# Preparation phase: new scratch layout, a four-bank job pipeline through the ring, and early issue of the first step's loads

A Trainium2 kernel in raw Bass, reviewed for correctness before it was run.

## The reference

~~~python
import numpy as np
import jax
import jax.numpy as jnp
def _softmax(x, axis=-1):
    return jax.nn.softmax(x, axis=axis)
def _gelu(x):
    return jax.nn.gelu(x, approximate=True)
def _silu(x):
    return jax.nn.silu(x)
def _sigmoid(x):
    return jax.nn.sigmoid(x)
def _layernorm(x, axis=-1, eps=1e-05):
    m = jnp.mean(x, axis=axis, keepdims=True)
    v = jnp.var(x, axis=axis, keepdims=True)
    return (x - m) / jnp.sqrt(v + eps)
def _scatter_add(tgt, idx, src, axis=0):
    return tgt.at[idx].add(src)
def _segment_sum(src, seg, n):
    return jax.ops.segment_sum(src, seg, n)
kernel_name = 'mk_seq_preln_d1_jaxref_r8_88239e'
def setup_inputs(seed: int=0):
    np.random.seed(seed)
    _w = jnp.asarray
    def _L0_attn_setup():
        import jax, jax.numpy as jnp
        import numpy as np
        INDIM = 128
        NHEADS = 16
        DK = INDIM // NHEADS
        DV = INDIM // NHEADS
        B, S = (4, 256)
        key = jax.random.key(seed)
        ks = jax.random.split(key, 5)
        x = jax.random.normal(ks[0], (B, S, INDIM), dtype=jnp.float32)
        std_qk = np.sqrt(2.0 / (INDIM + DK)).astype(np.float32)
        std_v = np.sqrt(2.0 / (INDIM + DV)).astype(np.float32)
        Wq = jax.random.normal(ks[1], (NHEADS * DK, INDIM), dtype=jnp.float32) * std_qk
        Wk = jax.random.normal(ks[2], (NHEADS * DK, INDIM), dtype=jnp.float32) * std_qk
        Wv = jax.random.normal(ks[3], (NHEADS * DV, INDIM), dtype=jnp.float32) * std_v
        std_o = np.sqrt(2.0 / (NHEADS * DV + INDIM)).astype(np.float32)
        Wo = jax.random.normal(ks[4], (INDIM, NHEADS * DV), dtype=jnp.float32) * std_o
        bq = jnp.zeros((NHEADS * DK,), jnp.float32)
        bk = jnp.zeros((NHEADS * DK,), jnp.float32)
        bv = jnp.zeros((NHEADS * DV,), jnp.float32)
        bo = jnp.zeros((INDIM,), jnp.float32)
        return {'x': x, 'Wq': Wq, 'bq': bq, 'Wk': Wk, 'bk': bk, 'Wv': Wv, 'bv': bv, 'Wo': Wo, 'bo': bo}
    _L0_attn_in = _L0_attn_setup()
    def _L0_ffn_setup():
        import jax, jax.numpy as jnp
        import numpy as np
        NUM_NOD = 6
        MAX_PREV = 5
        NUM_EDGE = 20
        D = 128
        H = 8
        LN_EPS = 1e-06
        def _layernorm(x, g, b):
            mu = jnp.mean(x, axis=-1, keepdims=True)
            var = jnp.mean(jnp.square(x - mu), axis=-1, keepdims=True)
            return (x - mu) * jax.lax.rsqrt(var + LN_EPS) * g + b
        def _mha(q, k, v, wq, wk, wv, wo):
            B, S, d = q.shape
            dh = d // H
            qh = (q @ wq).reshape(B, S, H, dh)
            kh = (k @ wk).reshape(B, S, H, dh)
            vh = (v @ wv).reshape(B, S, H, dh)
            scores = jnp.einsum('bqhd,bkhd->bhqk', qh, kh) / jnp.sqrt(jnp.asarray(dh, q.dtype))
            attn = jax.nn.softmax(scores, axis=-1)
            ctx = jnp.einsum('bhqk,bkhd->bqhd', attn, vh).reshape(B, S, d)
            return ctx @ wo
        key = jax.random.key(seed)
        ks = jax.random.split(key, 12)
        B, S = (8, 128)
        scale = 1.0 / np.sqrt(D)
        return {'inputs': jax.random.normal(ks[0], (B, S, D), jnp.float32), 'ew': jax.random.uniform(ks[1], (NUM_NOD, 3), jnp.float32), 'act_w': jax.random.uniform(ks[2], (NUM_NOD,), jnp.float32), 'We': jax.random.normal(ks[3], (NUM_EDGE, D, D), jnp.float32) * scale, 'be': jnp.zeros((NUM_EDGE, D), jnp.float32), 'Wq': jax.random.normal(ks[4], (NUM_NOD, D, D), jnp.float32) * scale, 'Wk': jax.random.normal(ks[5], (NUM_NOD, D, D), jnp.float32) * scale, 'Wv': jax.random.normal(ks[6], (NUM_NOD, D, D), jnp.float32) * scale, 'Wo': jax.random.normal(ks[7], (NUM_NOD, D, D), jnp.float32) * scale, 'ln_g': jnp.ones((D,), jnp.float32), 'ln_b': jnp.zeros((D,), jnp.float32)}
    _L0_ffn_in = _L0_ffn_setup()
    _d = {'L0_attn_x': _L0_attn_in['x'], 'L0_attn_Wq': _L0_attn_in['Wq'], 'L0_attn_bq': _L0_attn_in['bq'], 'L0_attn_Wk': _L0_attn_in['Wk'], 'L0_attn_bk': _L0_attn_in['bk'], 'L0_attn_Wv': _L0_attn_in['Wv'], 'L0_attn_bv': _L0_attn_in['bv'], 'L0_attn_Wo': _L0_attn_in['Wo'], 'L0_attn_bo': _L0_attn_in['bo'], 'L0_ffn_ew': _L0_ffn_in['ew'], 'L0_ffn_act_w': _L0_ffn_in['act_w'], 'L0_ffn_We': _L0_ffn_in['We'], 'L0_ffn_be': _L0_ffn_in['be'], 'L0_ffn_Wq': _L0_ffn_in['Wq'], 'L0_ffn_Wk': _L0_ffn_in['Wk'], 'L0_ffn_Wv': _L0_ffn_in['Wv'], 'L0_ffn_Wo': _L0_ffn_in['Wo'], 'L0_ffn_ln_g': _L0_ffn_in['ln_g'], 'L0_ffn_ln_b': _L0_ffn_in['ln_b']}
    _x0 = _d['L0_attn_x']
    _d['L0_attn_x'] = jax.random.normal(jax.random.fold_in(jax.random.key(seed), 1), (4, 1024, 128), dtype=_x0.dtype)
    del _x0
    return _d
def reference(L0_attn_x, L0_attn_Wq, L0_attn_bq, L0_attn_Wk, L0_attn_bk, L0_attn_Wv, L0_attn_bv, L0_attn_Wo, L0_attn_bo, L0_ffn_ew, L0_ffn_act_w, L0_ffn_We, L0_ffn_be, L0_ffn_Wq, L0_ffn_Wk, L0_ffn_Wv, L0_ffn_Wo, L0_ffn_ln_g, L0_ffn_ln_b):
    def _L0_attn_ref(x, Wq, bq, Wk, bk, Wv, bv, Wo, bo):
        import jax, jax.numpy as jnp
        import numpy as np
        INDIM = 128
        NHEADS = 16
        DK = INDIM // NHEADS
        DV = INDIM // NHEADS
        B, S = (4, 256)
        b, s, _ = x.shape
        q = (x @ Wq.T + bq).reshape(b, s, NHEADS, DK)
        k = (x @ Wk.T + bk).reshape(b, s, NHEADS, DK)
        v = (x @ Wv.T + bv).reshape(b, s, NHEADS, DV)
        w = jnp.einsum('bshd,bzhd->bhsz', q, k)
        w = w / jnp.sqrt(jnp.float32(DV))
        w = jax.nn.softmax(w, axis=-1)
        vw = jnp.einsum('bhsz,bzhd->bshd', w, v)
        vw = vw.reshape(b, s, NHEADS * DV)
        out = vw @ Wo.T + bo
        return out
    def _L0_ffn_ref(inputs, ew, act_w, We, be, Wq, Wk, Wv, Wo, ln_g, ln_b):
        import jax, jax.numpy as jnp
        import numpy as np
        NUM_NOD = 6
        MAX_PREV = 5
        NUM_EDGE = 20
        D = 128
        H = 8
        LN_EPS = 1e-06
        def _layernorm(x, g, b):
            mu = jnp.mean(x, axis=-1, keepdims=True)
            var = jnp.mean(jnp.square(x - mu), axis=-1, keepdims=True)
            return (x - mu) * jax.lax.rsqrt(var + LN_EPS) * g + b
        def _mha(q, k, v, wq, wk, wv, wo):
            B, S, d = q.shape
            dh = d // H
            qh = (q @ wq).reshape(B, S, H, dh)
            kh = (k @ wk).reshape(B, S, H, dh)
            vh = (v @ wv).reshape(B, S, H, dh)
            scores = jnp.einsum('bqhd,bkhd->bhqk', qh, kh) / jnp.sqrt(jnp.asarray(dh, q.dtype))
            attn = jax.nn.softmax(scores, axis=-1)
            ctx = jnp.einsum('bhqk,bkhd->bqhd', attn, vh).reshape(B, S, d)
            return ctx @ wo
        nodes = {-1: inputs}
        lind = 0
        for c in range(NUM_NOD):
            nsrc = min(c + 1, MAX_PREV)
            snode = c - nsrc
            eq, ek, ev = (lind + nsrc - 1, lind, lind + nsrc // 2)
            in_q, in_k, in_v = (c - 1, snode, snode + nsrc // 2)
            q = ew[c, 0] * (nodes[in_q] @ We[eq] + be[eq])
            k = ew[c, 1] * (nodes[in_k] @ We[ek] + be[ek])
            v = ew[c, 2] * (nodes[in_v] @ We[ev] + be[ev])
            o = _mha(q, k, v, Wq[c], Wk[c], Wv[c], Wo[c])
            nodes[c] = act_w[c] * o + q
            lind += nsrc
        out = nodes[NUM_NOD - 1]
        return _layernorm(out, ln_g, ln_b)
    x = L0_attn_x
    x = x + _L0_attn_ref(_layernorm(x, axis=-1), L0_attn_Wq, L0_attn_bq, L0_attn_Wk, L0_attn_bk, L0_attn_Wv, L0_attn_bv, L0_attn_Wo, L0_attn_bo)
    x = x + _L0_ffn_ref(_layernorm(x, axis=-1), L0_ffn_ew, L0_ffn_act_w, L0_ffn_We, L0_ffn_be, L0_ffn_Wq, L0_ffn_Wk, L0_ffn_Wv, L0_ffn_Wo, L0_ffn_ln_g, L0_ffn_ln_b)
    return x
_drawn_inputs = setup_inputs
def setup_inputs(seed=0):
    import zlib
    import numpy as np
    out = dict(_drawn_inputs(seed))
    spreads = {'L0_attn_bq': (0.0, 0.439),
     'L0_attn_bk': (0.0, 2.0),
     'L0_attn_bv': (0.0, 0.1),
     'L0_attn_bo': (0.0, 0.1),
     'L0_ffn_be': (0.0, 0.1),
     'L0_ffn_ln_g': (1.0, 0.2),
     'L0_ffn_ln_b': (0.0, 0.1)}
    factors = {'L0_ffn_Wq': 64.0, 'L0_ffn_Wk': 64.0}
    for name, (base, spread) in spreads.items():
        noise = np.random.default_rng([zlib.crc32(name.encode()), seed]).standard_normal(out[name].shape)
        drawn = base * np.exp(spread * noise) if base else spread * noise
        out[name] = jnp.asarray(drawn.astype(out[name].dtype))
    for name, factor in factors.items():
        out[name] = (out[name] * factor).astype(out[name].dtype)
    return out
~~~

## The kernel before

This version passed the check below.

Parts that the change does not touch are left out, as marked.

~~~python
from contextlib import ExitStack
import concourse.bass as bass
from concourse import mybir
F32 = mybir.dt.float32
BF16 = mybir.dt.bfloat16
ALU = mybir.AluOpType
ACT = mybir.ActivationFunctionType
AX = mybir.AxisListType
D = 128
B = 4
S = 1024
NODES = 6
MAX_PREV = 5
HEADS = 8
DH = 16
TERMS = 6
KR = TERMS * DH
KM = KR + 3
GROUP = 4
NB = S // 128
ATTN_STEPS = 2 * B
STEPS = ATTN_STEPS + NODES * B
SLOTS = 32
PRING = 4
AT_MROW1, AT_K, AT_Q1, AT_Q, AT_V, AT_OUT, AT_T1, AT_MROW0, AT_T2 = 1, 2, 4, 6, 11, 14, 17, 19, 29
AT_DEN, AT_RDEN = 2, 8
# ... lines 27 to 93 left out
TOTAL = {g: {} for g in range(G0, STEPS + 4)}
# ... lines 95 to 99 left out
def value(name, g, pair=None, add=0, times=1):
# ... lines 101 to 103 left out
    return v + times * (TOTAL[g + 2][name] - TOTAL[g][name]) * pair
def wait(eng, sem, v):
    if not isinstance(v, int) or v > 0:
        eng.wait_ge(sem, v)
LOOPS = [(1, 4), (9, 10)]
def iterations(eng, body, first=G0, last=STEPS):
    g = first
    while g <= last:
# ... lines 112 to 128 left out
def preln_attention_cell(nc, x, Wq, bq, Wk, bk, Wv, bv, Wo, bo, ew, act_w, We, be, fWq, fWk, fWv, fWo, ln_g, ln_b, out):
    EDGES = edges()
    A_COLS = 3 * D + 3
    O_COLS = 2 * D + 1
    SETS = 2 + NODES
    def dram(name, shape, dt=F32):
        return nc.dram_tensor(name, shape, dt).ap()
# ... lines 136 to 146 left out
    with ExitStack() as ctx:
        def sb(name, shape, dt=F32):
            return ctx.enter_context(nc.sbuf_tensor(name, shape, dt))
        def psum(name, shape):
            return ctx.enter_context(nc.psum_tensor(name, shape, F32))
        def sem(name):
            return ctx.enter_context(nc.semaphore(name))
# ... lines 154 to 179 left out
        xtok = sb("xtok", [128, NB, D])
        xhat = sb("xhat", [128, NB, D])
        stats = sb("stats", [128, NB, 6])
        mv = sb("mv", [128, NB, 2])
# ... lines 184 to 188 left out
        identb = sb("identb", [128, 128], BF16)
        gain = sb("gain", [128, D])
        shift = sb("shift", [128, D])
        sc = psum("sc", [128, 3, 512])
        ring = psum("ring", [128, 2, 2, 512])
        acc = psum("acc", [128, 512])
        raw = probs[:, :, :, :].rearrange("p a b c -> p (a b c)")[:, 0:(4 + 7 * NODES) * D].rearrange(
            "p (m d) -> p m d", d=D)
        prep = v_sb[:, :, :, :, :].rearrange("p a b c d -> p (a b c d)")
        half_q = q_aug[:, 1, :, :].rearrange("p a b -> p (a b)").bitcast(F32)
        half_k = k_aug[:, 1, :, :].rearrange("p a b -> p (a b)").bitcast(F32)
        st_a = half_q[:, 0:SETS * A_COLS].rearrange("p (s c) -> p s c", s=SETS)
        st_o = half_q[:, SETS * A_COLS:SETS * A_COLS + 2 * O_COLS].rearrange("p (s c) -> p s c", s=2)
        st_v = half_k[:, 0:SETS * D].rearrange("p (s c) -> p s c", s=SETS)
        st_z = half_k[:, SETS * D:SETS * D + NODES * O_COLS].rearrange("p (s c) -> p s c", s=NODES)
        x_in = [ctx_t[:, b // 2, b % 2, :].rearrange("p (k d) -> p k d", k=NB) for b in range(B)]
        x_out = [rden_b[:, 0, :], rden_b[:, 1, :], node_t[:, :], rest_t[:, :]]
        ones_col = prep[:, 2561:2562]
        wek_t, wev_t, wo_t = prep[:, 0:D], prep[:, D:2 * D], prep[:, 2 * D:3 * D]
        wo_c = prep[:, 3 * D:7 * D].rearrange("p (t j e) -> p t j e", t=4, j=4)
        ew_b = prep[:, 896:896 + 3 * NODES]
        aw_b = prep[:, 920:920 + NODES]
        be_c = prep[:, 928:928 + 20]
        be_rows = prep[0:20, 2688:2688 + D]
        bes = prep[:, 950:950 + 2 * NODES]
        vb = prep[:, 964:964 + NODES]
        bvo = prep[:, 972:974]
        bo_col = prep[:, 974:975]
        rows = prep[0:1, 1024:1024 + NODES * D]
        brow = prep[0:1, 2048:2048 + 4 * D].rearrange("p (w h c) -> p w h c", w=2, h=2)
        one = prep[0:1, 2560:2561]
        names = """prep_in1 prep_in2 prep_x_stored prep_ln prep_jobs prep_evac prep_made prep_stored prep_zero prep_ones prep_zeroed prep_cleared
            prep_id prep_x prep_norm prep_step ones_set consts
            scores_ready exp_done pv_done acc_ready acc_free ring_full ring_free0 ring_free1
            k_split q_split m_split k_step q_step m_step pool_tick dve_tick sp_tick
            mrow_dram mrow_loaded0 mrow_loaded1 parts_stored aug_loaded0 aug_loaded1
            den_stored den_loaded rden_done rden_stored rden_loaded ctx_done ctx_step q1_stored node_stored loaded x1_loaded
            tok_stored tok_step var_ready sd_done rstd_done xhat_done xt_stored final_step final_stored""".split()
        s = {n: sem(n) for n in names}
        ring_free = [s["ring_free0"], s["ring_free1"]]
# ... lines 229 to 231 left out
        def ring_use(g, use):
            at = ring_uses(g).index(use)
            return at, (TOTAL[g]["ring"] + at) % 2
        def claim(pe, g, pair, use):
            at, r = ring_use(g, use)
            n = TOTAL[g]["ring"] + at
            v = n // 2
            if pair is not None:
                v = v + (TOTAL[g + 2]["ring"] - TOTAL[g]["ring"]) // 2 * pair
            wait(pe, ring_free[r], v)
            return ring[:, r]
        def filled(eng, g, pair, use):
            at, r = ring_use(g, use)
            eng.wait_ge(s["ring_full"], value("ring", g, pair, at + 1))
            return ring[:, r], ring_free[r]
        def evacuated(eng, g, pair, use):
            at, r = ring_use(g, use)
            v = (TOTAL[g]["ring"] + at) // 2 + 1
            if pair is not None:
                v = v + (TOTAL[g + 2]["ring"] - TOTAL[g]["ring"]) // 2 * pair
            eng.wait_ge(ring_free[r], v)
            if eng.engine == mybir.EngineType.SP and pair is not None:
                eng.sem_inc(s["sp_tick"], 1)
        def evacuated_before(eng, g, pair):
            n = TOTAL[g]["ring"] - 1
            v = n // 2 + 1
            if pair is not None:
                v = v + (TOTAL[g + 2]["ring"] - TOTAL[g]["ring"]) // 2 * pair
            eng.wait_ge(ring_free[n % 2], v)
        def flat(region):
            return region.rearrange("p a b -> p (a b)")
        JOBS = [("wt", w) for w in range(3)] + [("bcol", 0), ("x_t", 0), ("xhat_t", 0)]
        FIRST_JOBS = len(JOBS)
        JOBS += [("x_t", 1), ("xhat_t", 1), ("wo_t", 0), ("bo", 0)] + [("wo_c", t) for t in range(4)] + [("be", 0)]
        JOBS += [(kind, c) for c in range(NODES) for kind in ("wek_t", "wev_t", "wkk", "wvv", "cols", "row")]
        JOBS += [(kind, b) for b in (2, 3) for kind in ("x_t", "xhat_t")]
        job_at = {j: n for n, j in enumerate(JOBS)}
        N_IN1 = 3 + 4
        N_IN2 = 7 + 7 * NODES + 1
        N_STORED1 = 4
        N_STORED = 2 * B + 2 + 3 + 3 * NODES
        @block.sync
        def _(sp):
            def load(dst, src, part):
                sp.dma_start(dst, src).then_inc(s[f"prep_in{part}"], 16)
            def x_store(b, what):
                sp.wait_ge(s["prep_evac"], job_at[what, b] + 1)
                dst, m = (resid[2 * b], 2 * b) if what == "x_t" else (xt[b], 2 * b + 1)
                sp.dma_start(dst, x_out[m % 4]).then_inc(s["prep_x_stored"], 16)
            for b in range(B):
                sp.dma_start(x_in[b], x[b].rearrange("(k p) d -> p k d", p=128)).then_inc(s["prep_x"], 16)
                if b == 0:
                    for n, w in enumerate((Wq, Wk, Wv)):
                        load(raw[:, n, :], w, 1)
                    sp.wait_ge(s["prep_zero"], 1)
                    for w, bias in enumerate((bq, bk)):
                        for h in range(2):
                            load(brow[:, w, h, :].rearrange("p (a e) -> p a e", e=DH)[:, :, 0:8],
                                 bias[64 * h:64 * h + 64].rearrange("(o a e) -> o a e", o=1, e=8), 1)
            load(raw[:, 3, :], Wo, 2)
            load(be_rows, be, 2)
            load(bvo[:, 0:1], bv.rearrange("(d o) -> d o", o=1), 2)
            load(bvo[:, 1:2], bo.rearrange("(d o) -> d o", o=1), 2)
            load(ew_b, ew.rearrange("(o c) w -> o (c w)", o=1).partition_broadcast(128), 2)
            load(aw_b, act_w.rearrange("(o c) -> o c", o=1).partition_broadcast(128), 2)
            load(gain[:, :], ln_g.rearrange("(o c) -> o c", o=1).partition_broadcast(128), 2)
            load(shift[:, :], ln_b.rearrange("(o c) -> o c", o=1).partition_broadcast(128), 2)
            for c, (eq, ek, ev) in enumerate(EDGES):
                for n, w in enumerate((We[eq], We[ek], We[ev], fWq[c], fWk[c], fWv[c], fWo[c])):
                    load(raw[:, 4 + 7 * c + n, :], w, 2)
            x_store(0, "x_t")
            x_store(0, "xhat_t")
            for h in range(2):
                sp.dma_start(set_a[h], st_a[:, h, :]).then_inc(s["prep_x_stored"], 16)
            sp.wait_ge(s["prep_x_stored"], 16 * N_STORED1)
            def second_part():
                x_store(1, "x_t")
                x_store(1, "xhat_t")
                sp.wait_ge(s["prep_cleared"], 2)
                for c in range(NODES):
                    sp.wait_ge(s["prep_step"], 3)
                    sp.dma_start(set_o[2 + c], st_z[:, c, :]).then_inc(s["prep_zeroed"], 16)
                sp.wait_ge(s["prep_evac"], job_at["row", NODES - 1] + 1)
                sp.dma_start(set_a[2:].rearrange("s p c -> p s c"), st_a[:, 2:, :]).then_inc(s["prep_stored"], 16)
                sp.dma_start(set_v.rearrange("s p c -> p s c"), st_v).then_inc(s["prep_stored"], 16)
                sp.dma_start(set_o[0:2].rearrange("s p c -> p s c"), st_o).then_inc(s["prep_stored"], 16)
                sp.wait_ge(s["prep_zeroed"], 16 * NODES)
                for c in range(NODES):
                    for hg in range(2):
                        sp.dma_start(set_o[2 + c, :, hg * D:hg * D + D].rearrange("(j e) o -> j e o", e=32)[:, 0:DH, :],
                                     fWo[c][64 * hg:64 * hg + 64, :].rearrange("(j d) o -> j d o", j=4)).then_inc(s["prep_stored"], 16)
                    sp.dma_start(set_o[2 + c, DH:DH + 1, 0:D], rows[:, c * D:(c + 1) * D]).then_inc(s["prep_stored"], 16)
                for b in (2, 3):
                    x_store(b, "x_t")
                    x_store(b, "xhat_t")
                sp.wait_ge(s["prep_stored"], 16 * (3 + 3 * NODES))
                sp.wait_ge(s["prep_x_stored"], 16 * (N_STORED1 + 6))
            def hold(eng, sem_, v):
                wait(eng, sem_, v)
                if not isinstance(v, int):
                    eng.sem_inc(s["sp_tick"], 1)
# ... lines 333 to 336 left out
            def source(step, which):
                if isinstance(step, int) and step < ATTN_STEPS:
                    return step // 2
                t = step - ATTN_STEPS
# ... lines 341 to 346 left out
            def loads_for(g, pair):
# ... lines 348 to 352 left out
                if has_max(g):
                    st = g + 1 if pair is None else pair * 2 + (g + 1)
                    sp.dma_start(xv[:, :], xt[source(st, "v")]).then_inc(s["loaded"], 16)
                    sp.dma_start(w_v[:, :], set_v[weight_set(st)]).then_inc(s["loaded"], 16)
                if has_out(g):
                    st = g - 1 if pair is None else pair * 2 + (g - 1)
                    sp.dma_start(w_o[:, :], set_o[weight_set(st)]).then_inc(s["loaded"], 16)
                    at = st if g - 1 < ATTN_STEPS else st + STEPS
                    sp.dma_start(res_sb[:, :], resid[at]).then_inc(s["loaded"], 16)
            def aug_loads(g, hg):
                par = g % 2
# ... lines 364 to 366 left out
                for t, (pk, pq) in enumerate([(0, 0), (0, 1), (0, 2), (1, 0), (1, 1), (2, 0)]):
                    sp.dma_start(k_aug[DH * t:DH * t + DH, par, heads, :], src_k[pk]).then_inc(aug_loaded[hg], 16)
                    sp.dma_start(q_aug[DH * t:DH * t + DH, par, heads, :], src_q[pq]).then_inc(aug_loaded[hg], 16)
            def mrow_move(g, pair, hg, par, done, before):
                evacuated(sp, g, pair, ("mrow", hg))
                hold(sp, mrow_loaded[hg], before)
# ... lines 373 to 378 left out
            def body(g, pair):
# ... lines 380 to 393 left out
                if has_out(g):
# ... lines 395 to 397 left out
                    for j in range(GROUP):
                        src = rdens.rearrange("(g h) t -> h g t", g=2)[j:j + 1]
                        sp.dma_start(rden_b[32 * j:32 * j + 32, :, :], src.broadcast_to([32, 2, S])).then_inc(s["rden_loaded"], 16)
                if has_proj(g):
                    st = g + 2 if pair is None else pair * 2 + (g + 2)
# ... lines 403 to 423 left out
                if tail(g):
                    b = (g - 1) // 2 if pair is None else pair + (g - 1) // 2
                    if tail(g) == "mid":
                        evacuated(sp, g, pair, ("t1", 0))
                        sp.dma_start(x1_tok[b], xtok[:, :, :]).then_inc(s["tok_stored"], 16)
                        evacuated(sp, g, pair, ("t2", 0))
                        sp.dma_start(xt[b + 4], rest2).then_inc(s["xt_stored"], 16)
                    else:
                        hold(sp, s["final_step"], value("last", g, pair, 3, 3))
                        sp.dma_start(out[(g - 1) % B].rearrange("(k p) d -> p k d", p=128), xhat[:, :, :]).then_inc(s["final_stored"], 16)
                if g == G0:
                    aug_loads(g, 1)
                    second_part()
                if g < STEPS:
                    n = g + 1
                    if has_proj(g):
                        evacuated(sp, g, pair, ("q", 0))
                        hold(sp, s["q1_stored"], value("proj", g, pair, 16, 16))
                    if has_max(g):
                        evacuated(sp, g, pair, ("v", 0))
                    if has_out(g):
                        evacuated(sp, g, pair, ("out", 0))
                    if has_out(g) and tail(g) == "":
                        hold(sp, s["node_stored"], node_value(g, pair))
                    if tail(g) == "mid":
                        hold(sp, s["xt_stored"], value("mid", g, pair, 16, 16))
                        hold(sp, s["tok_stored"], value("mid", g, pair, 16, 16))
                    loads_for(n, pair)
                if has_proj(g) and g > G0:
                    if has_b(g):
                        hold(sp, s["scores_ready"], value("scores", g, pair, 128))
                    aug_loads(g, 1)
            def node_value(g, pair):
                n = sum(1 for i in range(G0, g + 1) if has_out(i) and tail(i) == "")
                if pair is None:
                    return 16 * n
                per = sum(1 for i in (g + 1, g + 2) if has_out(i) and tail(i) == "")
                return 16 * n + 16 * per * pair
            rest2 = rest_t[:, :]
            res_tok = rest_t[:, :].rearrange("p (k d) -> p k d", k=NB)
            loads_for(G0, None)
            for g in range(G0, LOOPS[1][0]):
                body(g, None)
            iterations(sp, body, LOOPS[1][0])
            hold(sp, s["final_stored"], 16 * B)
            hold(sp, s["node_stored"], node_value(STEPS, None))
            hold(sp, s["mrow_dram"], value("mrow", STEPS, None, 0, 16))
        @block.tensor
        def _(pe):
            def jobs(first, last_job):
                for n in range(first, last_job):
                    kind, i = JOBS[n]
                    region = ring[:, n % 2]
                    out1 = region[:, 0, 0:D]
                    after = n - 1
                    base = 4 + 7 * i
                    if kind == "be":
                        pe.wait_ge(s["prep_evac"], after)
                        last = pe.transpose(out1[:, 0:20], be_rows, ident[0:20, 0:20])
                    elif kind == "wt":
                        wait(pe, s["prep_evac"], after)
                        last = pe.transpose(out1, raw[:, i, :], ident[:, :])
                    elif kind == "bcol":
                        wait(pe, s["prep_evac"], after)
                        for w in range(2):
                            for h in range(2):
                                last = pe.matmul(region[:, 0, 2 * w + h:2 * w + h + 1], brow[:, w, h, :], one, start=True, stop=True)
                    elif kind == "wo_t":
                        wait(pe, s["prep_evac"], after)
                        last = pe.transpose(out1, raw[:, 3, :], ident[:, :])
                    elif kind == "bo":
                        pe.wait_ge(s["prep_evac"], n)
                        last = pe.matmul(out1[:, 0:1], wo_t, bvo[:, 0:1], start=True, stop=True)
                    elif kind == "wo_c":
                        wait(pe, s["prep_evac"], after)
                        pe.wait_ge(s["prep_step"], 2)
                        last = pe.transpose(out1, wo_c[:, i].rearrange("p j e -> p (j e)"), ident[:, :])
                    elif kind in ("wek_t", "wev_t"):
                        wait(pe, s["prep_evac"], after)
                        last = pe.transpose(out1, raw[:, base + (1 if kind == "wek_t" else 2), :], ident[:, :])
                    elif kind in ("wkk", "wvv"):
                        pe.wait_ge(s["prep_evac"], n)
                        w, at = (wek_t, 4) if kind == "wkk" else (wev_t, 5)
                        last = pe.matmul(out1, w, raw[:, base + at, :], start=True, stop=True)
                    elif kind == "cols":
                        wait(pe, s["prep_evac"], after)
                        pe.matmul(out1[:, 0:1], raw[:, base + 4, :], bes[:, 2 * i:2 * i + 1], start=True, stop=True)
                        last = pe.matmul(out1[:, 1:2], raw[:, base + 5, :], bes[:, 2 * i + 1:2 * i + 2], start=True, stop=True)
                    elif kind == "row":
                        pe.wait_ge(s["prep_evac"], n)
                        last = pe.matmul(out1[0:1, :], vb[:, i:i + 1], raw[:, base + 6, :], start=True, stop=True)
                    else:
                        if kind == "x_t":
                            wait(pe, s["prep_evac"], after)
                            pe.wait_ge(s["prep_x"], 16 * (i + 1))
                            src = x_in[i]
                        else:
                            wait(pe, s["prep_evac"], after)
                            pe.wait_ge(s["prep_norm"], i + 1)
                            src = xhat
                        for k in range(NB):
                            last = pe.transpose(region[:, k // 4, 128 * (k % 4):128 * (k % 4) + 128], src[:, k, :], ident[:, :])
                    last.then_inc(s["prep_jobs"], 1)
            def project(g, pair, use, w, src, ready=None):
                region = claim(pe, g, pair, use)
                for half in range(2):
                    last = pe.matmul(region[:, half, :], w, src[:, 512 * half:512 * half + 512], start=True, stop=True)
                last.then_inc(s["ring_full"], 1)
            def chore(g, pair, use):
# ... lines 533 to 541 left out
                elif kind == "v":
                    pe.wait_ge(s["loaded"], value("loads", g + 1, pair))
                    region = claim(pe, g, pair, use)
                    for k in range(NB):
                        last = pe.matmul(region[:, k // 4, 128 * (k % 4):128 * (k % 4) + 128],
                                         xv[:, 128 * k:128 * k + 128], w_v[:, :], start=True, stop=True)
                    last.then_inc(s["ring_full"], 1)
                elif kind == "mrow":
# ... lines 550 to 575 left out
            def score(g, pair, n, j):
                i = 4 * n + j
                before = i - 2 if i >= 3 else (-1, 0, -2)[i]
                wait(pe, s["exp_done"], value("scores", g, pair, before))
                hg, qh, kc = n // 16, n // 8 % 2, n % 8
                h = GROUP * hg + j
                pe.matmul(sc[:, i % 3, :], k_aug[0:KM, g % 2, h, 128 * kc:128 * kc + 128],
                          q_aug[0:KM, g % 2, h, 512 * qh:512 * qh + 512], start=True, stop=True).then_inc(s["scores_ready"], 1)
            def max_scores(g, pair, u):
                hg, qb, h = u // 32, u % 32 // 4, u // 32 * GROUP + u % 4
# ... lines 586 to 591 left out
            def pv(g, pair, t):
# ... lines 593 to 595 left out
                if kc == 0:
                    wait(pe, s["acc_free"], value("acc", g, pair, t_in // 8 + has_out(g)))
                for j in range(GROUP):
                    last = pe.matmul(acc[32 * j:32 * j + 32, :], v_sb[:, par, kc, GROUP * hg + j, :],
# ... lines 600 to 623 left out
            pe.wait_ge(s["prep_in1"], 16 * N_IN1)
            pe.wait_ge(s["prep_step"], 1)
            jobs(0, FIRST_JOBS)
            pe.wait_ge(s["prep_evac"], FIRST_JOBS)
            body(G0, None)
            pe.wait_ge(s["prep_in2"], 16 * N_IN2)
            evacuated(pe, G0, None, ("q1", 0))
            evacuated(pe, G0, None, ("q", 0))
            jobs(FIRST_JOBS, len(JOBS))
            pe.wait_ge(s["prep_evac"], len(JOBS))
            pe.wait_ge(s["consts"], 2)
            pe.wait_ge(s["ones_set"], 2)
            iterations(pe, body, G0 + 1)
        @block.scalar
        def _(act):
# ... lines 639 to 670 left out
            for b in range(1, B):
                deviation(b)
            act.wait_ge(s["prep_evac"], len(JOBS))
            act.wait_ge(s["prep_stored"], 16 * (3 + 3 * NODES))
            act.wait_ge(s["prep_x_stored"], 16 * (N_STORED1 + 6))
            iterations(act, body, G0 + 1)
        @block.gpsimd
        def _(pool):
# ... lines 679 to 686 left out
            pool.wait_ge(s["consts"], 1)
            def split(src, parts, tmp, step, first, done):
                pool.sem_inc(s["pool_tick"], 1)
                pool.tensor_copy(parts[0], src).then_inc(step, 1)
                pool.wait_ge(step, first + 1)
                pool.tensor_tensor(tmp, src, parts[0], ALU.subtract).then_inc(step, 1)
                pool.wait_ge(step, first + 2)
                pool.sem_inc(s["pool_tick"], 1)
# ... lines 695 to 704 left out
            def context(g, pair):
                wait(pool, s["k_split"], value("proj", g, pair, int(has_proj(g))))
                pool.wait_ge(s["rden_loaded"], value("out", g, pair, 16 * GROUP, 16 * GROUP))
                part = ctx_t[:, (g - 1) % 2, :, :]
                pool.tensor_tensor(part, part, rden_b[:, :, :], ALU.mult).then_inc(s["ctx_done"], 1)
            def body(g, pair):
                if has_b(g):
                    m_split(g, pair, 1, 0)
                if has_proj(g):
                    for use, src, parts, step, done in (("k", k32, ksp, "k_step", "k_split"), ("q", q32, qsp, "q_step", "q_split")):
# ... lines 715 to 717 left out
                        if use == "q":
                            pool.wait_ge(s["k_split"], value("proj", g, pair, 1))
                            if has_out(g):
                                pool.wait_ge(s["ctx_done"], value("out", g, pair, 1))
                        split(src[:, :], [parts[:, a, :] for a in range(3)], rest[:, :], s[step],
                              value("proj", g, pair, 0, 3), s[done])
                        if use == "k" and has_out(g):
                            context(g, pair)
                elif has_out(g):
                    context(g, pair)
                if has_max(g):
                    m_split(g, pair, 0, int(has_b(g)))
            body(G0, None)
            pool.wait_ge(s["q_split"], 1)
            pool.wait_ge(s["prep_evac"], len(JOBS))
            pool.wait_ge(s["prep_stored"], 16 * (3 + 3 * NODES))
            for par in range(2):
                if par:
# ... lines 736 to 739 left out
            pool.wait_ge(s["consts"], 2)
            iterations(pool, body, G0 + 1)
        @block.vector
        def _(dve):
            dve.memset(prep[:, :], 0.0).then_inc(s["prep_zero"], 1)
            dve.memset(st_a[:, :, :], 0.0).then_inc(s["prep_cleared"], 1)
            dve.memset(half_k[:, 0:SETS * D + NODES * O_COLS], 0.0).then_inc(s["prep_cleared"], 1)
            dve.wait_ge(s["prep_zero"], 1)
            dve.wait_ge(s["prep_cleared"], 2)
            dve.memset(prep[:, 2560:2562], 1.0).then_inc(s["prep_step"], 1)
            dve.wait_ge(s["prep_id"], 2)
            for h in range(2):
                dve.tensor_copy(st_a[:, h, 0:D], ident[:, :])
            def chore(g, pair, use):
                kind, hg = use
                if kind not in ("k", "q1", "q", "v", "mrow"):
                    return
                region, free = filled(dve, g, pair, use)
                if kind == "v":
# ... lines 759 to 766 left out
            def second_operands():
                dve.wait_ge(s["prep_in2"], 16 * N_IN2)
                dve.wait_ge(s["prep_step"], 1)
                for h in range(2):
                    dve.tensor_copy(st_o[:, h, 2 * D:], ones_col)
                for t in range(4):
                    last = dve.tensor_copy(wo_c[:, t, :, 0:8], raw[:, 3, 32 * t:32 * t + 32].rearrange("p (j e) -> p j e", e=8))
                last.then_inc(s["prep_step"], 1)
                for c in range(NODES):
                    base = 4 + 7 * c
                    dve.tensor_scalar(st_a[:, 2 + c, 0:D], raw[:, base, :], ew_b[:, 3 * c:3 * c + 1], None, ALU.mult)
                    dve.tensor_scalar(st_a[:, 2 + c, D:2 * D], raw[:, base + 3, :], DH ** -0.5, None, ALU.mult)
                    last = dve.tensor_copy(st_z[:, c, 2 * D:], aw_b[:, c:c + 1])
                last.then_inc(s["prep_step"], 1)
            factor = 8 ** -0.5
            for n, (kind, i) in enumerate(JOBS):
                region = ring[:, n % 2]
                out1 = region[:, 0, 0:D]
                if n == FIRST_JOBS:
                    for use in ring_uses(G0):
                        chore(G0, None, use)
                    second_operands()
                if kind == "x_t":
                    dve.wait_ge(s["prep_x"], 16 * (i + 1))
                    for k in range(NB):
                        last = dve.bn_stats(stats[:, k, :], x_in[i][:, k, :])
                    last.then_inc(s["prep_ln"], 1)
                    dve.wait_ge(s["prep_ln"], 1 + 3 * i)
# ... lines 795 to 802 left out
                    for k in range(NB):
                        last = dve.tensor_scalar(xhat[:, k, :], x_in[i][:, k, :], mv[:, k, 0:1], rstd[:, k:k + 1], ALU.subtract, ALU.mult)
                    last.then_inc(s["prep_norm"], 1)
                dve.wait_ge(s["prep_jobs"], n + 1)
                if kind == "be":
                    for c, edge in enumerate(EDGES):
                        for w, dst in ((1, bes[:, 2 * c:2 * c + 1]), (2, bes[:, 2 * c + 1:2 * c + 2]),
                                       (0, st_a[:, 2 + c, 3 * D:3 * D + 1])):
                            e = edge[w]
                            last = dve.tensor_scalar(dst, out1[:, e:e + 1], ew_b[:, 3 * c + w:3 * c + w + 1], None, ALU.mult)
                elif kind == "wt":
                    for h in range(2):
                        src = out1[:, 64 * h:64 * h + 64].rearrange("p (a e) -> p a e", e=8)
                        if i == 2:
                            dst = st_v[:, h, :]
                        else:
                            dst = st_a[:, h, D * (1 + i):D * (2 + i)]
                        last = dve.tensor_scalar(dst.rearrange("p (a e) -> p a e", e=DH)[:, :, 0:8], src,
                                                 factor if i == 0 else 1.0, None, ALU.mult)
                elif kind == "bcol":
                    for w in range(2):
                        for h in range(2):
                            last = dve.tensor_scalar(st_a[:, h, 3 * D + 1 + w:3 * D + 2 + w], region[:, 0, 2 * w + h:2 * w + h + 1],
                                                     1.0 if w else factor, None, ALU.mult)
                elif kind == "wo_t":
                    last = dve.tensor_copy(wo_t, out1)
                elif kind == "bo":
                    dve.wait_ge(s["prep_step"], 2)
                    last = dve.tensor_tensor(wo_c[:, 2, 0, DH:DH + 1], out1[:, 0:1], bvo[:, 1:2], ALU.add)
                elif kind == "wo_c":
                    last = dve.tensor_copy(st_o[:, i // 2, D * (i % 2):D * (i % 2) + D], out1)
                elif kind == "wek_t":
                    last = dve.tensor_scalar(wek_t, out1, ew_b[:, 3 * i + 1:3 * i + 2], None, ALU.mult)
                elif kind == "wev_t":
                    last = dve.tensor_scalar(wev_t, out1, ew_b[:, 3 * i + 2:3 * i + 3], None, ALU.mult)
                elif kind == "wkk":
                    last = dve.tensor_copy(st_a[:, 2 + i, 2 * D:3 * D], out1)
                elif kind == "wvv":
                    last = dve.tensor_copy(st_v[:, 2 + i, :], out1)
                elif kind == "cols":
                    dve.tensor_copy(st_a[:, 2 + i, 3 * D + 2:3 * D + 3], out1[:, 0:1])
                    last = dve.tensor_copy(vb[:, i:i + 1], out1[:, 1:2])
                elif kind == "row":
                    last = dve.tensor_copy(rows[:, i * D:(i + 1) * D], out1[0:1, :])
                elif kind == "x_t":
                    if i >= 2:
                        dve.wait_ge(s["prep_x_stored"], 16 * (N_STORED1 + 2 * (i - 2)))
                    last = dve.tensor_copy(x_out[2 * i % 4], flat(region))
                else:
                    last = dve.tensor_copy(x_out[(2 * i + 1) % 4], flat(region))
                last.then_inc(s["prep_evac"], 1)
            def tail_part(g, pair, n):
                k0 = n - AT_T1
# ... lines 856 to 874 left out
                elif k0 == 8:
# ... lines 876 to 878 left out
                    if tail(g) == "last":
                        wait(dve, s["final_stored"], value("last", g, pair, 0, 16))
                    for k in range(NB):
                        last = dve.tensor_scalar(xhat[:, k, :], xtok[:, k, :], mv[:, k, 0:1], rstd[:, k:k + 1], ALU.subtract, ALU.mult)
                    last.then_inc(s["xhat_done"], 1)
                elif k0 == 10 and tail(g) == "last":
                    dve.wait_ge(s["xhat_done"], value("tail", g, pair, 1))
                    dve.tensor_tensor(xhat[:, :, :], xhat[:, :, :], gain[:, :].rearrange("p (o d) -> p o d", o=1).broadcast_to([128, NB, D]),
                                      ALU.mult).then_inc(s["final_step"], 1)
                    dve.wait_ge(s["final_step"], value("last", g, pair, 1, 3))
                    dve.tensor_tensor(xhat[:, :, :], xhat[:, :, :], shift[:, :].rearrange("p (o d) -> p o d", o=1).broadcast_to([128, NB, D]),
# ... lines 890 to 894 left out
            def body(g, pair):
                for n in range(SLOTS):
                    for use in chores(g, n):
                        chore(g, pair, use)
                    if n == AT_OUT and has_out(g):
                        region, free = filled(dve, g, pair, ("out", 0))
                        dve.scalar_tensor_tensor(node_t[:, :], flat(region), w_o[:, 2 * D:2 * D + 1], res_sb[:, :],
                                                 ALU.mult, ALU.add).then_inc(free, 1)
                    if n == AT_RDEN and has_out(g):
                        dve.wait_ge(s["den_loaded"], value("out", g, pair, 16, 16))
# ... lines 905 to 907 left out
                    if has_max(g):
                        for u in (2 * n, 2 * n + 1):
                            region, free = filled(dve, g, pair, ("max", u))
                            dve.tensor_reduce(mx[:, u // 32, u % 32 // 4, u % 4:u % 4 + 1], region, AX.XY, ALU.max).then_inc(free, 1)
            iterations(dve, body, G0 + 1)
_INS = ["L0_attn_x", "L0_attn_Wq", "L0_attn_bq", "L0_attn_Wk", "L0_attn_bk", "L0_attn_Wv", "L0_attn_bv", "L0_attn_Wo",
        "L0_attn_bo", "L0_ffn_ew", "L0_ffn_act_w", "L0_ffn_We", "L0_ffn_be", "L0_ffn_Wq", "L0_ffn_Wk", "L0_ffn_Wv",
        "L0_ffn_Wo", "L0_ffn_ln_g", "L0_ffn_ln_b"]
def kernel(**inputs):
# ... lines 917 to 921 left out
    for name in _INS:
        a = np.ascontiguousarray(inputs[name])
        arrays[f"in_{name}"] = a
        args.append(nc.dram_tensor(f"in_{name}", a.shape, mybir.dt.from_np(a.dtype), kind="ExternalInput").ap())
    out = nc.dram_tensor("out", (B, S, D), F32, kind="ExternalOutput").ap()
# ... lines 927 to 930 left out
~~~

## The change

The change shortens the preparation before the main loop. Each small PE job now takes one of the four ring banks, with a computed wait in place of "previous job but one evacuated", and each node gets its own transposed-weight columns so that products need not follow their transposes directly. The bulk weight loads move behind the first attention loads. The two attention value sets are stored early, so the second step's loads can be issued before the rest of the preparation stores.

~~~diff
--- before.py
+++ after.py
@@ -202,22 +202,22 @@
         st_v = half_k[:, 0:SETS * D].rearrange("p (s c) -> p s c", s=SETS)
         st_z = half_k[:, SETS * D:SETS * D + NODES * O_COLS].rearrange("p (s c) -> p s c", s=NODES)
         x_in = [ctx_t[:, b // 2, b % 2, :].rearrange("p (k d) -> p k d", k=NB) for b in range(B)]
         x_out = [rden_b[:, 0, :], rden_b[:, 1, :], node_t[:, :], rest_t[:, :]]
-        ones_col = prep[:, 2561:2562]
-        wek_t, wev_t, wo_t = prep[:, 0:D], prep[:, D:2 * D], prep[:, 2 * D:3 * D]
-        wo_c = prep[:, 3 * D:7 * D].rearrange("p (t j e) -> p t j e", t=4, j=4)
-        ew_b = prep[:, 896:896 + 3 * NODES]
-        aw_b = prep[:, 920:920 + NODES]
-        be_c = prep[:, 928:928 + 20]
-        be_rows = prep[0:20, 2688:2688 + D]
-        bes = prep[:, 950:950 + 2 * NODES]
-        vb = prep[:, 964:964 + NODES]
-        bvo = prep[:, 972:974]
-        bo_col = prep[:, 974:975]
-        rows = prep[0:1, 1024:1024 + NODES * D]
-        brow = prep[0:1, 2048:2048 + 4 * D].rearrange("p (w h c) -> p w h c", w=2, h=2)
-        one = prep[0:1, 2560:2561]
+        at_we, at_wo, at_woc, at_small, at_rows, at_brow, at_be = 0, 1536, 1664, 2176, 2304, 3072, 3584
+        we_t = prep[:, at_we:at_we + 2 * NODES * D].rearrange("p (c w d) -> p c w d", w=2, d=D)
+        wo_t = prep[:, at_wo:at_wo + D]
+        wo_c = prep[:, at_woc:at_woc + 4 * D].rearrange("p (t j e) -> p t j e", t=4, j=4)
+        small = prep[:, at_small:at_small + 64]
+        ew_b, aw_b = small[:, 0:3 * NODES], small[:, 18:18 + NODES]
+        bes = small[:, 24:24 + 2 * NODES]
+        vb = small[:, 36:36 + NODES]
+        bvo = small[:, 42:44]
+        ones2 = small[:, 44:46]
+        ones_col, one = ones2[:, 0:1], ones2[0:1, 0:1]
+        rows = prep[0:1, at_rows:at_rows + NODES * D]
+        brow = prep[0:1, at_brow:at_brow + 4 * D].rearrange("p (w h c) -> p w h c", w=2, h=2)
+        be_rows = prep[0:20, at_be:at_be + D]
         names = """prep_in1 prep_in2 prep_x_stored prep_ln prep_jobs prep_evac prep_made prep_stored prep_zero prep_ones prep_zeroed prep_cleared
             prep_id prep_x prep_norm prep_step ones_set consts
             scores_ready exp_done pv_done acc_ready acc_free ring_full ring_free0 ring_free1
             k_split q_split m_split k_step q_step m_step pool_tick dve_tick sp_tick
@@ -261,15 +261,31 @@
         def flat(region):
             return region.rearrange("p a b -> p (a b)")
         JOBS = [("wt", w) for w in range(3)] + [("bcol", 0), ("x_t", 0), ("xhat_t", 0)]
         FIRST_JOBS = len(JOBS)
-        JOBS += [("x_t", 1), ("xhat_t", 1), ("wo_t", 0), ("bo", 0)] + [("wo_c", t) for t in range(4)] + [("be", 0)]
-        JOBS += [(kind, c) for c in range(NODES) for kind in ("wek_t", "wev_t", "wkk", "wvv", "cols", "row")]
+        JOBS += [("x_t", 1), ("xhat_t", 1), ("wo_t", 0), ("be", 0)]
+        JOBS += [(kind, c) for c in range(NODES) for kind in ("wek_t", "wev_t")] + [("bo", 0)]
+        JOBS += [("cols", c) for c in range(NODES)] + [("wo_c", t) for t in (0, 1, 3, 2)]
+        JOBS += [(kind, c) for c in range(NODES) for kind in ("wkk", "wvv", "row")]
         JOBS += [(kind, b) for b in (2, 3) for kind in ("x_t", "xhat_t")]
         job_at = {j: n for n, j in enumerate(JOBS)}
+        def job_banks(n):
+            return {2 * (n % 2), 2 * (n % 2) + 1} if JOBS[n][0] in ("x_t", "xhat_t") else {n % 4}
+        def job_place(n):
+            bank = min(job_banks(n))
+            return ring[:, bank // 2], ring[:, bank // 2, bank % 2, 0:D]
+        def job_after(n):
+            kind, i = JOBS[n]
+            reads = {"bo": ("wo_t", 0), "wkk": ("wek_t", i), "wvv": ("wev_t", i), "cols": ("be", 0), "row": ("cols", i)}
+            if kind == "wo_c" and i == 2:
+                reads["wo_c"] = ("bo", 0)
+            before = [m for m in range(n) if job_banks(m) & job_banks(n)]
+            if kind in reads:
+                before.append(job_at[reads[kind]])
+            return max(before, default=-1) + 1
         N_IN1 = 3 + 4
         N_IN2 = 7 + 7 * NODES + 1
-        N_STORED1 = 4
+        N_STORED1 = 6
         N_STORED = 2 * B + 2 + 3 + 3 * NODES
         @block.sync
         def _(sp):
             def load(dst, src, part):
@@ -287,23 +303,13 @@
                     for w, bias in enumerate((bq, bk)):
                         for h in range(2):
                             load(brow[:, w, h, :].rearrange("p (a e) -> p a e", e=DH)[:, :, 0:8],
                                  bias[64 * h:64 * h + 64].rearrange("(o a e) -> o a e", o=1, e=8), 1)
-            load(raw[:, 3, :], Wo, 2)
-            load(be_rows, be, 2)
-            load(bvo[:, 0:1], bv.rearrange("(d o) -> d o", o=1), 2)
-            load(bvo[:, 1:2], bo.rearrange("(d o) -> d o", o=1), 2)
-            load(ew_b, ew.rearrange("(o c) w -> o (c w)", o=1).partition_broadcast(128), 2)
-            load(aw_b, act_w.rearrange("(o c) -> o c", o=1).partition_broadcast(128), 2)
-            load(gain[:, :], ln_g.rearrange("(o c) -> o c", o=1).partition_broadcast(128), 2)
-            load(shift[:, :], ln_b.rearrange("(o c) -> o c", o=1).partition_broadcast(128), 2)
-            for c, (eq, ek, ev) in enumerate(EDGES):
-                for n, w in enumerate((We[eq], We[ek], We[ev], fWq[c], fWk[c], fWv[c], fWo[c])):
-                    load(raw[:, 4 + 7 * c + n, :], w, 2)
             x_store(0, "x_t")
             x_store(0, "xhat_t")
             for h in range(2):
                 sp.dma_start(set_a[h], st_a[:, h, :]).then_inc(s["prep_x_stored"], 16)
+                sp.dma_start(set_v[h], st_v[:, h, :]).then_inc(s["prep_x_stored"], 16)
             sp.wait_ge(s["prep_x_stored"], 16 * N_STORED1)
             def second_part():
                 x_store(1, "x_t")
                 x_store(1, "xhat_t")
@@ -312,9 +318,9 @@
                     sp.wait_ge(s["prep_step"], 3)
                     sp.dma_start(set_o[2 + c], st_z[:, c, :]).then_inc(s["prep_zeroed"], 16)
                 sp.wait_ge(s["prep_evac"], job_at["row", NODES - 1] + 1)
                 sp.dma_start(set_a[2:].rearrange("s p c -> p s c"), st_a[:, 2:, :]).then_inc(s["prep_stored"], 16)
-                sp.dma_start(set_v.rearrange("s p c -> p s c"), st_v).then_inc(s["prep_stored"], 16)
+                sp.dma_start(set_v[2:].rearrange("s p c -> p s c"), st_v[:, 2:, :]).then_inc(s["prep_stored"], 16)
                 sp.dma_start(set_o[0:2].rearrange("s p c -> p s c"), st_o).then_inc(s["prep_stored"], 16)
                 sp.wait_ge(s["prep_zeroed"], 16 * NODES)
                 for c in range(NODES):
                     for hg in range(2):
@@ -432,9 +438,8 @@
                         hold(sp, s["final_step"], value("last", g, pair, 3, 3))
                         sp.dma_start(out[(g - 1) % B].rearrange("(k p) d -> p k d", p=128), xhat[:, :, :]).then_inc(s["final_stored"], 16)
                 if g == G0:
                     aug_loads(g, 1)
-                    second_part()
                 if g < STEPS:
                     n = g + 1
                     if has_proj(g):
                         evacuated(sp, g, pair, ("q", 0))
@@ -448,8 +453,10 @@
                     if tail(g) == "mid":
                         hold(sp, s["xt_stored"], value("mid", g, pair, 16, 16))
                         hold(sp, s["tok_stored"], value("mid", g, pair, 16, 16))
                     loads_for(n, pair)
+                    if g == G0:
+                        second_part()
                 if has_proj(g) and g > G0:
                     if has_b(g):
                         hold(sp, s["scores_ready"], value("scores", g, pair, 128))
                     aug_loads(g, 1)
@@ -461,8 +468,19 @@
                 return 16 * n + 16 * per * pair
             rest2 = rest_t[:, :]
             res_tok = rest_t[:, :].rearrange("p (k d) -> p k d", k=NB)
             loads_for(G0, None)
+            load(raw[:, 3, :], Wo, 2)
+            load(be_rows, be, 2)
+            load(bvo[:, 0:1], bv.rearrange("(d o) -> d o", o=1), 2)
+            load(bvo[:, 1:2], bo.rearrange("(d o) -> d o", o=1), 2)
+            load(ew_b, ew.rearrange("(o c) w -> o (c w)", o=1).partition_broadcast(128), 2)
+            load(aw_b, act_w.rearrange("(o c) -> o c", o=1).partition_broadcast(128), 2)
+            load(gain[:, :], ln_g.rearrange("(o c) -> o c", o=1).partition_broadcast(128), 2)
+            load(shift[:, :], ln_b.rearrange("(o c) -> o c", o=1).partition_broadcast(128), 2)
+            for c, (eq, ek, ev) in enumerate(EDGES):
+                for n, w in enumerate((We[eq], We[ek], We[ev], fWq[c], fWk[c], fWv[c], fWo[c])):
+                    load(raw[:, 4 + 7 * c + n, :], w, 2)
             for g in range(G0, LOOPS[1][0]):
                 body(g, None)
             iterations(sp, body, LOOPS[1][0])
             hold(sp, s["final_stored"], 16 * B)
@@ -472,56 +490,42 @@
         def _(pe):
             def jobs(first, last_job):
                 for n in range(first, last_job):
                     kind, i = JOBS[n]
-                    region = ring[:, n % 2]
-                    out1 = region[:, 0, 0:D]
-                    after = n - 1
+                    region, out1 = job_place(n)
                     base = 4 + 7 * i
+                    wait(pe, s["prep_evac"], job_after(n))
                     if kind == "be":
-                        pe.wait_ge(s["prep_evac"], after)
                         last = pe.transpose(out1[:, 0:20], be_rows, ident[0:20, 0:20])
                     elif kind == "wt":
-                        wait(pe, s["prep_evac"], after)
                         last = pe.transpose(out1, raw[:, i, :], ident[:, :])
                     elif kind == "bcol":
-                        wait(pe, s["prep_evac"], after)
                         for w in range(2):
                             for h in range(2):
-                                last = pe.matmul(region[:, 0, 2 * w + h:2 * w + h + 1], brow[:, w, h, :], one, start=True, stop=True)
+                                last = pe.matmul(out1[:, 2 * w + h:2 * w + h + 1], brow[:, w, h, :], one, start=True, stop=True)
                     elif kind == "wo_t":
-                        wait(pe, s["prep_evac"], after)
                         last = pe.transpose(out1, raw[:, 3, :], ident[:, :])
                     elif kind == "bo":
-                        pe.wait_ge(s["prep_evac"], n)
                         last = pe.matmul(out1[:, 0:1], wo_t, bvo[:, 0:1], start=True, stop=True)
                     elif kind == "wo_c":
-                        wait(pe, s["prep_evac"], after)
                         pe.wait_ge(s["prep_step"], 2)
                         last = pe.transpose(out1, wo_c[:, i].rearrange("p j e -> p (j e)"), ident[:, :])
                     elif kind in ("wek_t", "wev_t"):
-                        wait(pe, s["prep_evac"], after)
                         last = pe.transpose(out1, raw[:, base + (1 if kind == "wek_t" else 2), :], ident[:, :])
                     elif kind in ("wkk", "wvv"):
-                        pe.wait_ge(s["prep_evac"], n)
-                        w, at = (wek_t, 4) if kind == "wkk" else (wev_t, 5)
-                        last = pe.matmul(out1, w, raw[:, base + at, :], start=True, stop=True)
+                        w = 0 if kind == "wkk" else 1
+                        last = pe.matmul(out1, we_t[:, i, w], raw[:, base + 4 + w, :], start=True, stop=True)
                     elif kind == "cols":
-                        wait(pe, s["prep_evac"], after)
                         pe.matmul(out1[:, 0:1], raw[:, base + 4, :], bes[:, 2 * i:2 * i + 1], start=True, stop=True)
                         last = pe.matmul(out1[:, 1:2], raw[:, base + 5, :], bes[:, 2 * i + 1:2 * i + 2], start=True, stop=True)
                     elif kind == "row":
-                        pe.wait_ge(s["prep_evac"], n)
                         last = pe.matmul(out1[0:1, :], vb[:, i:i + 1], raw[:, base + 6, :], start=True, stop=True)
                     else:
                         if kind == "x_t":
-                            wait(pe, s["prep_evac"], after)
                             pe.wait_ge(s["prep_x"], 16 * (i + 1))
-                            src = x_in[i]
                         else:
-                            wait(pe, s["prep_evac"], after)
                             pe.wait_ge(s["prep_norm"], i + 1)
-                            src = xhat
+                        src = x_in[i] if kind == "x_t" else xhat
                         for k in range(NB):
                             last = pe.transpose(region[:, k // 4, 128 * (k % 4):128 * (k % 4) + 128], src[:, k, :], ident[:, :])
                     last.then_inc(s["prep_jobs"], 1)
             def project(g, pair, use, w, src, ready=None):
@@ -745,9 +749,9 @@
             dve.memset(st_a[:, :, :], 0.0).then_inc(s["prep_cleared"], 1)
             dve.memset(half_k[:, 0:SETS * D + NODES * O_COLS], 0.0).then_inc(s["prep_cleared"], 1)
             dve.wait_ge(s["prep_zero"], 1)
             dve.wait_ge(s["prep_cleared"], 2)
-            dve.memset(prep[:, 2560:2562], 1.0).then_inc(s["prep_step"], 1)
+            dve.memset(ones2, 1.0).then_inc(s["prep_step"], 1)
             dve.wait_ge(s["prep_id"], 2)
             for h in range(2):
                 dve.tensor_copy(st_a[:, h, 0:D], ident[:, :])
             def chore(g, pair, use):
@@ -779,10 +783,9 @@
                     last = dve.tensor_copy(st_z[:, c, 2 * D:], aw_b[:, c:c + 1])
                 last.then_inc(s["prep_step"], 1)
             factor = 8 ** -0.5
             for n, (kind, i) in enumerate(JOBS):
-                region = ring[:, n % 2]
-                out1 = region[:, 0, 0:D]
+                region, out1 = job_place(n)
                 if n == FIRST_JOBS:
                     for use in ring_uses(G0):
                         chore(G0, None, use)
                     second_operands()
@@ -821,9 +824,9 @@
                                                  factor if i == 0 else 1.0, None, ALU.mult)
                 elif kind == "bcol":
                     for w in range(2):
                         for h in range(2):
-                            last = dve.tensor_scalar(st_a[:, h, 3 * D + 1 + w:3 * D + 2 + w], region[:, 0, 2 * w + h:2 * w + h + 1],
+                            last = dve.tensor_scalar(st_a[:, h, 3 * D + 1 + w:3 * D + 2 + w], out1[:, 2 * w + h:2 * w + h + 1],
                                                      1.0 if w else factor, None, ALU.mult)
                 elif kind == "wo_t":
                     last = dve.tensor_copy(wo_t, out1)
                 elif kind == "bo":
@@ -831,11 +834,11 @@
                     last = dve.tensor_tensor(wo_c[:, 2, 0, DH:DH + 1], out1[:, 0:1], bvo[:, 1:2], ALU.add)
                 elif kind == "wo_c":
                     last = dve.tensor_copy(st_o[:, i // 2, D * (i % 2):D * (i % 2) + D], out1)
                 elif kind == "wek_t":
-                    last = dve.tensor_scalar(wek_t, out1, ew_b[:, 3 * i + 1:3 * i + 2], None, ALU.mult)
+                    last = dve.tensor_scalar(we_t[:, i, 0], out1, ew_b[:, 3 * i + 1:3 * i + 2], None, ALU.mult)
                 elif kind == "wev_t":
-                    last = dve.tensor_scalar(wev_t, out1, ew_b[:, 3 * i + 2:3 * i + 3], None, ALU.mult)
+                    last = dve.tensor_scalar(we_t[:, i, 1], out1, ew_b[:, 3 * i + 2:3 * i + 3], None, ALU.mult)
                 elif kind == "wkk":
                     last = dve.tensor_copy(st_a[:, 2 + i, 2 * D:3 * D], out1)
                 elif kind == "wvv":
                     last = dve.tensor_copy(st_v[:, 2 + i, :], out1)
~~~

## The check

The check is the build for the chip, then a run in the instruction-level simulator with its race detector on. The run must end, and the outputs must be finite and agree with the reference within bounds. The ways it can end:

A. it passes
B. a data race: two accesses to the same memory (SBUF, PSUM or DRAM) that nothing orders, a PSUM bank conflict among them
C. a semaphore race: a wait that different increments can meet, or an increment or clear that is not ordered with a wait and can change what the wait sees
D. deadlock or hang: instructions wait on each other for ever, whether the build finds the cycle, the simulator stops, or the run times out
E. NaN or inf turns up in an output or on the way
F. wrong values: finite, but they differ from the reference by more than the check allows
G. a read of memory that was never written or still holds another tile's data, or an access out of bounds
H. the build refuses the kernel: no space, an operand or instruction that the hardware rules do not allow, or a check of the builder such as low-precision accumulation
I. the chip stops the program with an error

## The review, before the run

**Scratch layout.** `prep` flattens `v_sb`. Its last dimension must be 32, because `acc[32 * j:32 * j + 32, :]` takes 32 columns of it, so there are 2·8·8·32 = 4096 columns.
- The new regions are `we_t` 0–1536, `wo_t` to 1664, `wo_c` to 2176, `small` 2176–2240, `rows` 2304–3072, `brow` to 3584 and `be_rows` to 3712. They are disjoint and in bounds.
- Inside `small`: 18 + 6 + 12 + 6 + 2 + 2 = 46 of 64 columns.
- `dve.memset(prep[:, :], 0.0)` still covers everything, so the padding of `wo_c` and `brow` is zero.
- `be_c` and `bo_col` are dropped, and no shown line uses them.

**Ring banks.** `JOBS` still has 55 entries and the first six are unchanged.
- `wt` and `bcol` take banks 0–3. `x_t` 0 (banks 0, 1) waits for evac 2, and `xhat_t` 0 (banks 2, 3) waits for 4.
- `x_t` 1 (n=6) waits for 5, n=7 for 6, n=8 and n=9 for 7, n=10 and n=11 for 8. Small jobs after that wait for n−3.
- At the end, n=51 takes banks 2, 3 and waits for 51. n=52 waits for 50, n=53 for 52 and n=54 for 53.
- PE and DVE therefore never hold the same bank.
- Between the two job groups, `body(G0, None)` uses the ring. PE waits for evac 6 before it and for `q1` and `q` after it. `k` shares the half of `q`.

**Data read by PE jobs.**
- `wkk`/`wvv` (from n=33) need `wek_t`/`wev_t` (10–21).
- `bo` (22) needs `wo_t` (8), and `cols` (23–28) need `be` (9).
- `row` (from 35) needs its `cols`, and `wo_c` 2 (32) needs `bo` (22).
- `job_after` takes the maximum over these and the bank predecessor, and the bank wait already dominates.
- `wo_c` keeps `prep_step` ≥ 2. `bcol` no longer waits for evac, but `prep_in1` and `prep_step` ≥ 1 cover `brow` and `one`.
- Separate `we_t` slots remove the old overwrite hazard.

**Semaphore counts.**
- `prep_in2`: 8 + 42 = 50 = `N_IN2`.
- `prep_x_stored`: two x stores, two `set_a` and two `set_v` make 6 = `N_STORED1`. Six more x stores follow, matching `N_STORED1 + 6`.
- `prep_stored`: 3 + 18, unchanged.
- DVE's reuse of `x_out` for b = 2 and 3 waits for 96 and 128, so its stores are covered. The pattern of the 128 wait is unchanged from the passing version.

**Early stores and loads (least trusted place).** `loads_for(G0 + 1)` now precedes `second_part()`.
- Taking `G0` as −2, it reads `xt[0]`, `set_a[1]` and `set_v[0]`. All are stored before `sp.wait_ge(s["prep_x_stored"], 16 * N_STORED1)`.
- Later stores write `set_a[2:]`, `set_v[2:]` and `xt[1]` onward, which are disjoint DRAM.
- Its SBUF targets are freed by the existing `evacuated(... ("q", 0))` wait. The staging views shown do not include `xv` or `w_v`.
- `st_v[:, h, :]` is ready because SP waits for evac 6 and `wt` 2 is job 2.
- Pool reuses the staging half after `prep_stored`. The early `set_v` stores are ordered before that through SP's own wait, the same transitive route that `st_z` already uses.

**Deadlock.** DVE's `second_operands` waits for `prep_in2`, whose DMAs SP issues before `body(G0)`. SP's G0 waits ahead of `second_part()` need only the DVE chores, which come before `second_operands`, Pool's splits and SP's own stores. `x_t` 3 needs the b = 1 stores, the first act of `second_part`. No cycle was found.

**Reuse of v_sb.** PE waits for `ones_set` ≥ 2 before the loop. Pool gets there only after all jobs and all `prep_stored` stores, so `rows` in the second half of `v_sb` is safe. Any leftovers are finite.

**Numerics.** The same products are computed in the same dtypes. `wo_c` 3 before 2 is harmless because the destinations are indexed by `i`.

What remains is the omitted code, which could alias a buffer or use a removed name.

A 0.88, B 0.05, C 0.02, D 0.015, E 0.003, F 0.012, G 0.01, H 0.008, I 0.002

Forecast: A

## The result

The version passed the check.

## Which parts matter

Each of these was run through the same check:

- the change without its part at lines 291 to 316 (from `load(raw[:, 3, :], Wo, 2)`) of the kernel before: deadlocked ("DeadlockException: Deadlock detected! / simulate(): machine quiescent with 27 timeline(s) still parked — deadlock: /   core 0 I-121: parked on SemWait { wait: SyncWait { sync_type: semaphore, id: 102, ant_name: Some("prep_x_stored"), wait_mode: sem_ge_imm, wait_value: Some(96), wait_reg: None }, receive_overhead_ns: 0 }")

## Why

The one run with a part left out decides a count.

**The store count.** `N_STORED1` goes from 4 to 6. SP's first group issues two `x_store(0, ...)` and, for each of two `h`, one `set_a[h]` store and the new `set_v[h]` store. That is 6 · 16 = 96, exactly what `sp.wait_ge(s["prep_x_stored"], 16 * N_STORED1)` asks.

Without the part at lines 291 to 316 the `set_v[h]` stores are gone while `N_STORED1` stays 6. Only four stores, 64 counts, precede that wait in SP's program. Every other store that raises `prep_x_stored` is in `second_part()`, later in the same program, so SP waits for itself. The run stopped on `prep_x_stored` with `wait_value: Some(96)`.

The message does not name the engine. DVE's wait before `x_t` 2 also asks 96, but it comes much later in code order. SP's shortfall follows from the code alone. The bulk loads, which stand twice in that variant's code, play no part in it: the first copy comes before that wait, the second after it.

**The load moved ahead of `second_part()`.** `loads_for(n, pair)` reads `set_v` in DRAM when `has_max` holds for its own argument, here `n`. For the attention sets the early `set_v[h]` stores are complete once 96 is reached, since 96 is the total of everything issued so far. The later store is narrowed to `set_v[2:]`, so nothing rewrites what that load may be reading. Moving the load without the early stores would read unwritten DRAM. Not run.

**Staging.** `st_a`, `st_v` and `st_z` live in the parity-1 halves of `q_aug` and `k_aug`. `second_part()` is still inside `body(G0, None)` and ends by waiting for `prep_stored` and `prep_x_stored`, so SP's next step cannot load over them first.

**Four banks.** `job_after(n)` takes the latest earlier job that shares a bank or produces an operand, plus one. DVE evacuates in order, so `prep_evac` at that value means the bank is empty.
- A small job preceded by four small ones waits for n − 3.
- The `x_t`/`xhat_t` jobs take two banks. At n = 51 to 54 they wait for 51, 50, 52 and 53.

**Operands.** The new job order puts each producer far ahead:
- `wek_t` 0 is n = 10, and `wkk` 0 is n = 33 and waits for 30.
- `cols` 0 is n = 23, and `row` 0 is n = 35 and waits for 32.
- `bo` is n = 22, and `wo_c` 2 is n = 32 and waits for 29.

With the old order, `wkk` right behind `wev_t` and `wek_t`, a bank wait alone would be too weak; the `reads` table would then be what counts. In the new order a single shared `wek_t` region would be overwritten by later nodes before use, which the twelve `we_t` slots prevent. Not run.

**Scratch.** The regions of `prep` end at 3712 and do not overlap, and `small` uses 46 of its 64 columns. `prep_in2` still gets 8 + 42 = 50 loads, equal to `N_IN2`.

**Not settled.** No run isolates the bank rule, the scratch layout, the order of `JOBS` or the place of `second_part()`. For these the evidence is the pass of the whole change and the count by hand.

## On a chip

The DMA page says a semaphore shared by several DMAs in flight can reach a value through a later DMA's partial increments before an earlier one has landed. DVE's wait for 128 before `x_t` 3 is on such a semaphore, but SP issues the b = 2 stores only behind its wait for `prep_zeroed`, whose DMAs follow the b = 1 stores; the pattern was there before the change. No chip run is shown.

## The review in hindsight

The forecast was right. The deciding step was the count "two x stores, two `set_a` and two `set_v` make 6 = `N_STORED1`", and the run with a part left out shows a deadlock when two of those six stores are missing. The review also tied the early load to those same stores, which is why they exist, and it gave real wait values for the two-bank jobs.

One step goes further than the printed code: "`k` shares the half of `q`" depends on `ring_uses`, whose body is left out. The conclusion does not need it in this change, since the `evacuated` waits for `q1` and `q` stand as they did in the version that passed.

The remark on the 128 wait was fair in one point: it saw that the pattern was inherited.

## What to carry to other kernels

When stores are added to or taken from a group that ends in a wait on a literal total, recount the increments issued before the wait in that engine's own program; a total larger than that, with the rest issued only after the wait, is a self-deadlock. When a load is moved ahead of a block of stores, list what it reads and check that each piece is stored and waited for earlier, and that later stores leave it alone. When several DMAs share a semaphore, check whether any DMA beyond those a wait counts can be issued before the counted ones have landed; if one can, its partial increments may meet the wait early.
